# Expert weight loads in the MoE chunk loop moved from the sync queue to the scalar engine's queue

A Trainium2 kernel in raw Bass, reviewed for correctness before it was run.

## The reference

~~~python
import numpy as np
import jax
import jax.numpy as jnp
def _softmax(x, axis=-1):
    return jax.nn.softmax(x, axis=axis)
def _gelu(x):
    return jax.nn.gelu(x, approximate=True)
def _silu(x):
    return jax.nn.silu(x)
def _sigmoid(x):
    return jax.nn.sigmoid(x)
def _layernorm(x, axis=-1, eps=1e-05):
    m = jnp.mean(x, axis=axis, keepdims=True)
    v = jnp.var(x, axis=axis, keepdims=True)
    return (x - m) / jnp.sqrt(v + eps)
def _scatter_add(tgt, idx, src, axis=0):
    return tgt.at[idx].add(src)
def _segment_sum(src, seg, n):
    return jax.ops.segment_sum(src, seg, n)
kernel_name = 'mk_decoder_postln_d1_seqx_r4_542f23'
def setup_inputs(seed: int=0):
    np.random.seed(seed)
    _w = jnp.asarray
    def _rec_inputs():
        import jax
        import jax.numpy as jnp
        _rk = jax.random.key(seed)
        x = 7.22e-05 + 1 * jax.random.normal(jax.random.fold_in(_rk, 1), (8, 512, 256), jnp.float32)
        _lenS = 512 - jax.random.randint(jax.random.fold_in(_rk, 7), (8,), 0, max(1, 512 // 4) + 1, jnp.int32)
        _lenS2 = 512 - jax.random.randint(jax.random.fold_in(_rk, 8), (8,), 0, max(1, 512 // 4) + 1, jnp.int32)
        _ctx_1024P = jax.random.normal(jax.random.fold_in(_rk, 11), (8, 16, 256), jnp.float32)
        _ctx_1024c = jax.random.dirichlet(jax.random.fold_in(_rk, 511), 0.3 * jnp.ones((16,), jnp.float32), (8, 512))
        _ctx_1024t = jnp.einsum('bsk,bkd->bsd', _ctx_1024c, _ctx_1024P)
        _ctx_1024t = _ctx_1024t * jax.lax.rsqrt(jnp.mean(jnp.square(_ctx_1024t)) + 1e-12) * 0.953939
        ctx_1024 = 4.13588e-05 + 0.999923 * (_ctx_1024t + 0.3 * jax.random.normal(jax.random.fold_in(_rk, 611), (8, 512, 256), jnp.float32))
        return (x, ctx_1024)
    x, ctx_1024 = _rec_inputs()
    def _L0_attn_setup():
        import jax, jax.numpy as jnp
        import numpy as np
        EMBED_DIM = 256
        NUM_HEADS = 16
        HEAD_DIM = EMBED_DIM // NUM_HEADS
        ROPE_BASE = 10000.0
        def rotate_half(x):
            x1 = x[..., ::2]
            x2 = x[..., 1::2]
            return jnp.stack((-x2, x1), axis=-1).reshape(x.shape)
        def rope_tables(T, dim, dtype):
            inv_freq = 1.0 / ROPE_BASE ** (jnp.arange(0, dim, 2, dtype=jnp.float32) / dim)
            t = jnp.arange(T, dtype=jnp.float32)
            freqs = t[:, None] * inv_freq[None, :]
            emb = jnp.concatenate((freqs, freqs), axis=-1)
            return (jnp.cos(emb).astype(dtype), jnp.sin(emb).astype(dtype))
        key = jax.random.key(seed)
        kx, kq, ko = jax.random.split(key, 3)
        B, T, D = (2, 512, EMBED_DIM)
        x = jax.random.normal(kx, (B, T, D), dtype=jnp.float32)
        s = 1.0 / np.sqrt(D)
        Wqkv = jax.random.normal(kq, (D, 3 * D), dtype=jnp.float32) * s
        Wout = jax.random.normal(ko, (D, D), dtype=jnp.float32) * s
        return {'x': x, 'Wqkv': Wqkv, 'Wout': Wout}
    _L0_attn_all = _L0_attn_setup()
    _L0_attn_in = {k: v for k, v in _L0_attn_all.items() if k in ('Wqkv', 'Wout')}
    del _L0_attn_all
    def _L0_xattn_setup():
        import jax, jax.numpy as jnp
        import numpy as np
        from math import sqrt
        D_MODEL = 256
        N_HEAD = 16
        D_HEAD = D_MODEL // N_HEAD
        def _split_heads(x):
            B, L, D = x.shape
            return x.reshape(B, L, N_HEAD, D_HEAD).transpose(0, 2, 1, 3)
        key = jax.random.key(seed)
        ks = jax.random.split(key, 11)
        B, L = (4, 512)
        s = 1.0 / sqrt(D_MODEL)
        inp = {'q': jax.random.normal(ks[0], (B, L, D_MODEL), jnp.float32), 'k': jax.random.normal(ks[1], (B, L, D_MODEL), jnp.float32), 'v': jax.random.normal(ks[2], (B, L, D_MODEL), jnp.float32), 'w_q': jax.random.normal(ks[3], (D_MODEL, D_MODEL), jnp.float32) * s, 'b_q': jax.random.normal(ks[4], (D_MODEL,), jnp.float32) * s, 'w_k': jax.random.normal(ks[5], (D_MODEL, D_MODEL), jnp.float32) * s, 'b_k': jax.random.normal(ks[6], (D_MODEL,), jnp.float32) * s, 'w_v': jax.random.normal(ks[7], (D_MODEL, D_MODEL), jnp.float32) * s, 'b_v': jax.random.normal(ks[8], (D_MODEL,), jnp.float32) * s, 'w_o': jax.random.normal(ks[9], (D_MODEL, D_MODEL), jnp.float32) * s, 'b_o': jax.random.normal(ks[10], (D_MODEL,), jnp.float32) * s}
        return inp
    _L0_xattn_all = _L0_xattn_setup()
    _L0_xattn_in = {k: v for k, v in _L0_xattn_all.items() if k in ('w_q', 'b_q', 'w_k', 'b_k', 'w_v', 'b_v', 'w_o', 'b_o')}
    del _L0_xattn_all
    def _L0_ffn_setup():
        import math
        import jax, jax.numpy as jnp
        import numpy as np
        B, S, H = (4, 512, 256)
        E, K, I = (8, 2, 256)
        NSH = 2
        CF, RSF = (1.25, 1.0)
        key = jax.random.key(seed)
        ks = jax.random.split(key, 8)
        w = lambda k, sh: jax.random.normal(k, sh, dtype=jnp.float32) * 0.02
        return {'hidden_states': jax.random.normal(ks[0], (B, S, H), dtype=jnp.float32), 'gate_w': w(ks[1], (E, H)), 'we_gate': w(ks[2], (E, I, H)), 'we_up': w(ks[3], (E, I, H)), 'we_down': w(ks[4], (E, H, I)), 'ws_gate': w(ks[5], (NSH * I, H)), 'ws_up': w(ks[6], (NSH * I, H)), 'ws_down': w(ks[7], (H, NSH * I))}
    _L0_ffn_all = _L0_ffn_setup()
    _L0_ffn_in = {k: v for k, v in _L0_ffn_all.items() if k in ('gate_w', 'we_gate', 'we_up', 'we_down', 'ws_gate', 'ws_up', 'ws_down')}
    del _L0_ffn_all
    return {'x': x, 'ctx_1024': ctx_1024, 'L0_attn_Wqkv': _L0_attn_in['Wqkv'], 'L0_attn_Wout': _L0_attn_in['Wout'], 'L0_xattn_w_q': _L0_xattn_in['w_q'], 'L0_xattn_b_q': _L0_xattn_in['b_q'], 'L0_xattn_w_k': _L0_xattn_in['w_k'], 'L0_xattn_b_k': _L0_xattn_in['b_k'], 'L0_xattn_w_v': _L0_xattn_in['w_v'], 'L0_xattn_b_v': _L0_xattn_in['b_v'], 'L0_xattn_w_o': _L0_xattn_in['w_o'], 'L0_xattn_b_o': _L0_xattn_in['b_o'], 'L0_ffn_gate_w': _L0_ffn_in['gate_w'], 'L0_ffn_we_gate': _L0_ffn_in['we_gate'], 'L0_ffn_we_up': _L0_ffn_in['we_up'], 'L0_ffn_we_down': _L0_ffn_in['we_down'], 'L0_ffn_ws_gate': _L0_ffn_in['ws_gate'], 'L0_ffn_ws_up': _L0_ffn_in['ws_up'], 'L0_ffn_ws_down': _L0_ffn_in['ws_down']}
def reference(x, ctx_1024, L0_attn_Wqkv, L0_attn_Wout, L0_xattn_w_q, L0_xattn_b_q, L0_xattn_w_k, L0_xattn_b_k, L0_xattn_w_v, L0_xattn_b_v, L0_xattn_w_o, L0_xattn_b_o, L0_ffn_gate_w, L0_ffn_we_gate, L0_ffn_we_up, L0_ffn_we_down, L0_ffn_ws_gate, L0_ffn_ws_up, L0_ffn_ws_down):
    import jax
    import jax.numpy as jnp
    def _L0_attn_ref(x, Wqkv, Wout):
        import jax, jax.numpy as jnp
        import numpy as np
        EMBED_DIM = 256
        NUM_HEADS = 16
        HEAD_DIM = EMBED_DIM // NUM_HEADS
        ROPE_BASE = 10000.0
        def rotate_half(x):
            x1 = x[..., ::2]
            x2 = x[..., 1::2]
            return jnp.stack((-x2, x1), axis=-1).reshape(x.shape)
        def rope_tables(T, dim, dtype):
            inv_freq = 1.0 / ROPE_BASE ** (jnp.arange(0, dim, 2, dtype=jnp.float32) / dim)
            t = jnp.arange(T, dtype=jnp.float32)
            freqs = t[:, None] * inv_freq[None, :]
            emb = jnp.concatenate((freqs, freqs), axis=-1)
            return (jnp.cos(emb).astype(dtype), jnp.sin(emb).astype(dtype))
        B, T, D = x.shape
        H, hd = (NUM_HEADS, HEAD_DIM)
        qkv = x @ Wqkv
        q, k, v = jnp.split(qkv, 3, axis=-1)
        q = q.reshape(B, T, H, hd).transpose(0, 2, 1, 3)
        k = k.reshape(B, T, H, hd).transpose(0, 2, 1, 3)
        v = v.reshape(B, T, H, hd).transpose(0, 2, 1, 3)
        cos, sin = rope_tables(T, hd, x.dtype)
        cos = cos[None, None, :, :]
        sin = sin[None, None, :, :]
        q = q * cos + rotate_half(q) * sin
        k = k * cos + rotate_half(k) * sin
        scale = 1.0 / np.sqrt(hd).astype(np.float32)
        attn = jnp.einsum('bhtd,bhsd->bhts', q, k) * scale
        attn = jax.nn.softmax(attn, axis=-1)
        out = jnp.einsum('bhts,bhsd->bhtd', attn, v)
        out = out.transpose(0, 2, 1, 3).reshape(B, T, D)
        return out @ Wout
    def _L0_xattn_ref(q, k, v, w_q, b_q, w_k, b_k, w_v, b_v, w_o, b_o):
        import jax, jax.numpy as jnp
        import numpy as np
        from math import sqrt
        D_MODEL = 256
        N_HEAD = 16
        D_HEAD = D_MODEL // N_HEAD
        def _split_heads(x):
            B, L, D = x.shape
            return x.reshape(B, L, N_HEAD, D_HEAD).transpose(0, 2, 1, 3)
        qh = _split_heads(q @ w_q.T + b_q)
        kh = _split_heads(k @ w_k.T + b_k)
        vh = _split_heads(v @ w_v.T + b_v)
        scale = 1.0 / sqrt(D_HEAD)
        score = jnp.einsum('bhqd,bhkd->bhqk', qh, kh) * scale
        attn = jax.nn.softmax(score, axis=-1)
        out = jnp.einsum('bhqk,bhkd->bhqd', attn, vh)
        B, H, L, Dh = out.shape
        out = out.transpose(0, 2, 1, 3).reshape(B, L, D_MODEL)
        return out @ w_o.T + b_o
    def _L0_ffn_ref(hidden_states, gate_w, we_gate, we_up, we_down, ws_gate, ws_up, ws_down):
        import math
        import jax, jax.numpy as jnp
        import numpy as np
        B, S, H = (4, 512, 256)
        E, K, I = (8, 2, 256)
        NSH = 2
        CF, RSF = (1.25, 1.0)
        orig_shape = hidden_states.shape
        x = hidden_states.reshape(-1, H)
        N = x.shape[0]
        logits = x.astype(jnp.float32) @ gate_w.astype(jnp.float32).T
        scores = jax.nn.softmax(logits, axis=-1)
        topk_w, topk_idx = jax.lax.top_k(scores, K)
        topk_w = topk_w / (topk_w.sum(-1, keepdims=True) + 1e-20) * RSF
        capacity = math.ceil(CF * N * K / E)
        flat = topk_idx.reshape(-1)
        one_hot = jax.nn.one_hot(flat, E, dtype=jnp.int32)
        pos = jnp.cumsum(one_hot, axis=0) - 1
        pos_tok = jnp.take_along_axis(pos, flat[:, None], axis=1)[:, 0]
        keep = (pos_tok < capacity).reshape(N, K)
        topk_w = topk_w * keep.astype(topk_w.dtype)
        comb = jnp.zeros((N, E), jnp.float32).at[jnp.arange(N)[:, None], topk_idx].add(topk_w)
        g = jnp.einsum('nh,eih->nei', x, we_gate)
        u = jnp.einsum('nh,eih->nei', x, we_up)
        eo = jnp.einsum('nei,ehi->neh', jax.nn.silu(g) * u, we_down)
        y = jnp.einsum('neh,ne->nh', eo, comb)
        sh = jax.nn.silu(x @ ws_gate.T) * (x @ ws_up.T) @ ws_down.T
        return (y + sh).reshape(orig_shape)
    x = _layernorm(x + _L0_attn_ref(x, L0_attn_Wqkv, L0_attn_Wout), axis=-1)
    x = _layernorm(x + _L0_xattn_ref(x, ctx_1024, ctx_1024, L0_xattn_w_q, L0_xattn_b_q, L0_xattn_w_k, L0_xattn_b_k, L0_xattn_w_v, L0_xattn_b_v, L0_xattn_w_o, L0_xattn_b_o), axis=-1)
    x = _layernorm(x + _L0_ffn_ref(x, L0_ffn_gate_w, L0_ffn_we_gate, L0_ffn_we_up, L0_ffn_we_down, L0_ffn_ws_gate, L0_ffn_ws_up, L0_ffn_ws_down), axis=-1)
    return x
_drawn_inputs = setup_inputs
def setup_inputs(seed=0):
    import zlib
    import numpy as np
    out = dict(_drawn_inputs(seed))
    spreads = {}
    factors = {'L0_xattn_b_q': 4.585,
     'L0_xattn_b_k': 64.0,
     'L0_ffn_gate_w': 5.483,
     'L0_ffn_we_gate': 4.774,
     'L0_ffn_we_up': 4.721,
     'L0_ffn_we_down': 4.714,
     'L0_ffn_ws_gate': 4.644,
     'L0_ffn_ws_up': 4.579,
     'L0_ffn_ws_down': 4.582}
    for name, (base, spread) in spreads.items():
        noise = np.random.default_rng([zlib.crc32(name.encode()), seed]).standard_normal(out[name].shape)
        drawn = base * np.exp(spread * noise) if base else spread * noise
        out[name] = jnp.asarray(drawn.astype(out[name].dtype))
    for name, factor in factors.items():
        out[name] = (out[name] * factor).astype(out[name].dtype)
    return out
~~~

## The kernel before

This version passed the check below.

Parts that the change does not touch are left out, as marked.

~~~python
import concourse.bass as bass
from concourse import mybir
from contextlib import ExitStack
import numpy as np
F32 = mybir.dt.float32
F32R = mybir.dt.float32r
ALU = mybir.AluOpType
ACT = mybir.ActivationFunctionType
AX = mybir.AxisListType
P = 128
B, T, D = 8, 512, 256
H, HD = 16, 16
TT = T // P
FC = D // P
HG = 4
NG = H // HG
HM = H // FC
NSC, NMX = 2, 3
LEAD = 6
PV_AT = 2
JOB_AT = 3
STEPS = NG * TT
NMAX = H * TT
EPS = 1e-5
HI, LO = 0, 1
SLOTS = 4
WCOL = {n: i * D for i, n in enumerate(("q", "k", "v", "w0", "cq", "ck", "cv", "w1"))}
NW = len(WCOL) * D
FIRST, SECOND = 0, 1
SELF, CROSS = 0, 1
TASKS = {
# ... lines 32 to 46 left out
PER = {"q": 2, "k": 2, "v": 2, "ck": 2, "cv": 2, "xt": 2, "cq": 2, "nt0": 2, "nt1": 2, "w0": 2, "w1": 2,
       "ot0": TT, "ot1": TT, "nm0": NG, "nm1": NG, "x": 1, "c": 1}
ORDER = [task for half in (FIRST, SECOND) for s in sorted(TASKS[half]) for task in TASKS[half][s]
         if task[0] in PER and task[0] not in ("x", "c")]
assert len(ORDER) % 2 == 0
SPLIT = ("q", "k", "ck", "cq", "xt", "nt0", "nt1", "nm0", "nm1", "x", "c")
def exists(b):
    return not isinstance(b, int) or 0 <= b < B
def upto(kind, b, n):
    return b * PER[kind] + n + 1
def wait_alone(eng, s, value, met, least):
    value = value if isinstance(value, int) else eng.snap(eng.to_reg(value))
    eng.wait_ge(met, least)
    eng.wait_ge(s, value)
def attention_phase(nc, x, xT, cT, w_att, tables, b_cols, bo_rows, x2, hbm_self, hbm_ck, hbm_cq, slots_x):
    with ExitStack() as ctx:
        def sb(name, shape, dt=F32):
            return ctx.enter_context(nc.sbuf_tensor(name, shape, dt))
        def sem(name):
            return ctx.enter_context(nc.semaphore(name))
# ... lines 67 to 97 left out
        ps_sc = ctx.enter_context(nc.psum_tensor("ps_sc", [P, NSC, T], F32))
        ps_max = ctx.enter_context(nc.psum_tensor("ps_max", [P, NMX, T], F32))
        ps_out = ctx.enter_context(nc.psum_tensor("ps_out", [P, T], F32))
        ps_job = ctx.enter_context(nc.psum_tensor("ps_job", [P, 2, T], F32))
# ... lines 102 to 105 left out
        in_sem = {n: sem(f"{n}_in") for n in ("x", "c", "xin")}
        job_done = {k: sem(f"{k}_done") for k in PER if k not in ("x", "c")}
        read = {k: sem(f"{k}_read") for k in job_done}
        hi_done = {k: sem(f"{k}_hi") for k in SPLIT}
# ... lines 110 to 124 left out
        def instances(half, k):
# ... lines 126 to 130 left out
            h, p, prv = half, k, None
            while prv is None and not (isinstance(p, int) and p < -1):
                h, p = (SECOND, p - 1) if h == FIRST else (FIRST, p)
                prv = one(h, p)
# ... lines 135 to 160 left out
        def _(sp):
# ... lines 162 to 173 left out
            def stack(inst, before, g):
                a, b = inst
                m, rows = g // 2, slice(64 * (g % 2), 64 * (g % 2) + 64)
                if before:
                    free = before[1] * NMAX + 4 * TT * (g + 1)
                    free = free if isinstance(free, int) else sp.snap(sp.to_reg(free))
                if a == SELF:
                    sp.wait_ge(self_out[m], b * 16 + 16)
                else:
                    out_c = b * 16 + 16
                    out_c = out_c if isinstance(out_c, int) else sp.snap(sp.to_reg(out_c))
                    sp.wait_ge(ck_out, out_c)
                    sp.wait_ge(cq_out, out_c)
# ... lines 187 to 197 left out
            def load(name, dst, src, b, ready):
                if ready is not None:
                    wait_alone(sp, *ready, consts_dma, 48)
                sp.dma_start(dst, src[b, :, :, :]).then_inc(in_sem[name], 16)
            def half(h, k):
                cur, nxt, prv = instances(h, k)
                last = cur or prv
                if h == SECOND and isinstance(k, int) and k == -1:
                    sp.wait_ge(consts, 7)
                    sp.wait_ge(w_hi, 1)
# ... lines 208 to 217 left out
                for s in range(STEPS):
                    for kind, n, b in tasks(h, s, k):
                        if kind in ("nm0", "nm1"):
                            mrows(int(kind[2]), b, n)
                    if h == FIRST and s == 3 and exists(k - 1):
                        sp.wait_ge(lo_done["ck"], upto("ck", k - 1, 1))
# ... lines 224 to 242 left out
        def _(pool):
# ... lines 244 to 257 left out
            def half(h, k):
                for s in range(STEPS):
                    for kind, n, b in tasks(h, s, k):
# ... lines 261 to 275 left out
                        if kind in ("w0", "w1"):
                            a, at = int(kind[1]), slice(2 * n, 2 * n + 2)
                            pool.wait_ge(mv_done[a], b * TT + 2 * n + 2)
                            nc.gpsimd.tensor_tensor(rstd[:, at, :], mv[:, at, 1:2], eps[:, at, :], ALU.add) \
# ... lines 280 to 291 left out
        def _(act):
# ... lines 293 to 299 left out
            def split_hi(kind, b, n, out, value, bias=None):
                if kind in job_done and kind not in ("q", "k"):
                    act.wait_ge(job_done[kind], upto(kind, b, n))
                if bias is None:
# ... lines 304 to 316 left out
            def task(kind, n, b, cur, prv):
# ... lines 318 to 356 left out
                if kind in ("nm0", "nm1"):
                    a = int(kind[2])
                    if n >= 2:
                        mrow_wait((a, b), n - 2)
                    elif n == 1 and prv:
                        mrow_wait(prv, 3)
                    elif n == 0 and (cur or prv):
                        mrow_wait(cur or prv, 2)
                    split_hi(kind, b, n, mst[:, n % 2, HI, :], bank(kind, n)[0:HG * TT, 0:P])
            def half(h, k):
                cur, nxt, prv = instances(h, k)
                if h == FIRST and isinstance(k, int) and k == 0:
                    act.wait_ge(w_ready, 5)
                older = instances(prv[0], prv[1] + prv[0])[2] if prv else None
# ... lines 371 to 390 left out
        def _(dve):
# ... lines 392 to 417 left out
            def task(kind, n, b):
# ... lines 419 to 445 left out
                if kind in ("ot0", "ot1"):
                    a = int(kind[2])
                    heads = bank(kind, n).rearrange("p (h e) -> p h e", h=H)
                    if n == 0:
# ... lines 450 to 458 left out
                if kind in ("w0", "w1"):
                    a, at = int(kind[1]), slice(2 * n, 2 * n + 2)
                    if a == SELF:
                        dve.wait_ge(in_sem["xin"], b * 16 + 16)
                        wait_done(dve, roped["k"], "k", b + 1, 1)
                        if not exists(b + 1) and n == 0 and exists(b - 2):
                            dve.wait_ge(x2_out, (b - 2) * 16 + 16)
                    else:
                        dve.wait_ge(x1b_done, b * TT + 2 * n + 2)
                        if n == 0:
                            dve.wait_ge(ln_done[SELF], (b + 1 if exists(b + 1) else b) * TT + TT)
                        if n == 0 and not exists(b + 1) and exists(b - 1):
                            dve.wait_ge(x2_out, (b - 1) * 16 + 16)
                    dve.wait_ge(job_done[kind], upto(kind, b, n))
# ... lines 473 to 480 left out
                if kind in ("ln0", "ln1"):
                    a = int(kind[2])
                    if a == SELF:
                        wait_done(dve, job_done["xt"], "xt", b - 1, 1)
# ... lines 485 to 490 left out
            def half(h, k):
                cur, nxt, prv = instances(h, k)
                for s in range(STEPS):
# ... lines 494 to 496 left out
                    for j in range(HG):
                        if turn:
                            inst, n = turn[j]
                            maximum(inst, prv if inst is cur else cur or prv, n)
            every_period(dve, half)
        @block.tensor
        def _(pe):
# ... lines 504 to 540 left out
            def job(kind, n, b, k):
# ... lines 542 to 551 left out
                elif kind in ("ot0", "ot1"):
                    pe.wait_ge(oev_done[int(kind[2])], b * NG + NG)
                    for g in range(NG):
                        ins = nc.tensor.transpose(bank(kind, n)[:, P * g:P * g + P], ot[:, g, P * n:P * n + P], ident[:, :])
# ... lines 556 to 566 left out
                else:
                    a = int(kind[2])
                    pe.wait_ge(max_done[a], b * NMAX + (n + 1) * HG * TT)
                    ins = nc.tensor.transpose(bank(kind, n)[0:HG * TT, 0:P], nm[:, n % 2, :], ident[:, :])
# ... lines 571 to 608 left out
            def half(h, k):
                cur, nxt, prv = instances(h, k)
                if h == FIRST and isinstance(k, int) and k == 0:
                    pe.wait_ge(w_ready, 5)
                for s in range(STEPS):
                    ahead = [(inst, prv if inst is cur else cur or prv, n) for inst, n in maxima_of(s, cur, nxt)]
                    for j in range(HG):
                        if j == PV_AT:
# ... lines 617 to 629 left out
NE = 8
NSHARED = 2
EXPERTS = list(range(NE, NE + NSHARED)) + list(range(NE))
NX = len(EXPERTS)
I = 256
IC = I // P
CAP = -(-5 * B * T * 2 // (4 * NE))
PLACES = NE * CAP
CH = 256
CT = CH // P
NCH = CAP // CH
CHUNKS = NE * NCH
CLEAR = PLACES // (B * P)
# ... lines 643 to 645 left out
ROUTE_STEPS = 29
SELECTED = 16
CHOSEN = 19
TOKENS = B * T
ROW_W, ROW_N = D, D + NE
ROW = D + 2 * NE
PICKS = 3
KEPT = NCH
HELD = 3
EARLY = 2
JOBS = [(i, 0) for i in range(B)] + [(i, 1) for i in range(B - EARLY, B)] + [(i, 1) for i in range(B - EARLY)]
LATE = B + EARLY
MARGIN = 4
def moe_phase(nc, x2, slots_x, sums, w_moe, w_gate, index, numbers, out):
    with ExitStack() as ctx:
        def sb(name, shape, dt=F32):
            return ctx.enter_context(nc.sbuf_tensor(name, shape, dt))
        def sem(name):
            return ctx.enter_context(nc.semaphore(name))
        w1 = sb("we1", [P, 2, 3, FC, I], F32R)
        wraw = sb("weraw", [P, 2, 3, FC, I])
        wg = sb("wg", [P, 2, FC, NE], F32R)
        wgraw = sb("wgraw", [P, FC, NE])
# ... lines 669 to 701 left out
        with nc.sbuf_tensor("we", [P, 3, 2, 3, FC, I], F32R) as shared_room:
# ... lines 703 to 707 left out
        ps_gu = ctx.enter_context(nc.psum_tensor("ps_gu", [P, 4, T], F32))
        ps_dn = ctx.enter_context(nc.psum_tensor("ps_dn", [P, 2, T], F32))
        ps_t = ctx.enter_context(nc.psum_tensor("ps_t", [P, 2, T], F32))
        logits = ps_t[:, 1, 0:TT * NE].rearrange("p (t e) -> p t e", t=TT)
        counts = ps_t[:, 1, P:P + (TT + 1) * NE].rearrange("p (t e) -> p t e", e=NE)
        w_in = [sem("w_in0"), sem("w_in1")]
        wg_in, idx_in = sem("wg_in"), sem("idx_in")
        w_hi, w_lo, consts, ready = sem("we_hi"), sem("we_lo"), sem("consts2"), sem("ready")
        x_in = [sem(f"x2_in{q}") for q in range(HELD)]
        xt_done, xhi_done, xlo_done = sem("xt2_done"), sem("xhi_done"), sem("xlo_done")
# ... lines 718 to 733 left out
        out_done = sem("out_done")
        TURNS, NJ = B * FC, len(JOBS)
        PER_BLOCK = 16 * 2 * TT
        block = ctx.enter_context(nc.Block())
        def after(eng, s, value):
            if not (isinstance(value, int) and value <= 0):
                eng.wait_ge(s, value)
        def by_pairs(eng, count, body, unit=1):
            def pair(k):
                for j in range(2 * unit):
                    body(k, j)
            pair(0)
            if count > 4 * unit:
                with eng.Fori(1, count // (2 * unit) - 1) as k:
                    pair(k)
            pair(count // (2 * unit) - 1)
        def chunk_of(kk, j):
            return 2 * NCH * kk + j
        def is_chunk(g):
            return not isinstance(g, int) or 0 <= g < CHUNKS
        def of_job(j, c):
            return 2 * j + c + 1 + (CHUNKS if j >= LATE else 0)
        def of_chunk(g):
            return 2 * LATE + g + 1
        def split_next(kk, j):
            e, c = 2 * kk + j // NCH, j % NCH
            if c != 2 or (isinstance(e, int) and not 1 <= e < NE - 1):
                return None
            n = e + 1 + NSHARED
            par = (j // NCH + 1) % 2
            return n, par, (kk + 1 if par else kk + 2) + 1
        even_rows = sums[0:TOKENS, :].rearrange("(i t p) d -> i p t d", t=TT, p=P)
        odd_rows = x2[0:TOKENS, :].rearrange("(i t p) d -> i p t d", t=TT, p=P)
        @block.sync
        def _(sp):
            def load_block(i):
                sp.dma_start(xin[:, i % HELD, :, 0:D], odd_rows[i]).then_inc(x_in[i % HELD], 16)
            def load_weights(n, expert):
                sp.dma_start(wraw[:, n % 2, :, :, :], w_moe[expert]).then_inc(w_in[n % 2], 16)
            sp.dma_start(wgraw[:, :, :], w_gate).then_inc(wg_in, 16)
            load_block(0)
            load_weights(0, EXPERTS[0])
            sp.dma_start(idx[:, :, :, :], index).then_inc(idx_in, 16)
            sp.dma_start(tok[:, :, :], numbers[:, 0:TT, :]).then_inc(idx_in, 16)
            sp.dma_start(spare[:, :, :, :].rearrange("p c t o -> p (c t) o"), numbers[:, TT:, :]).then_inc(idx_in, 16)
            load_block(1)
            load_weights(1, EXPERTS[1])
            load_block(2)
            sp.wait_ge(w_lo, 1)
            load_weights(2, EXPERTS[2])
            for i in range(B):
                sp.wait_ge(ym_done, 2 * i + 2)
                sp.dma_start(even_rows[i], ym[:, i % MARGIN, :, :]).then_inc(sums_out[i % 2], 16)
                if i + HELD < B:
                    sp.wait_ge(scattered[i % HELD], PER_BLOCK * (i // HELD + 1))
                    load_block(i + HELD)
                if i < 3:
                    sp.wait_ge(w_lo, i + 2)
                    load_weights(i + 3, EXPERTS[i + 3])
                if i == 4:
                    for rows in (sums, x2):
                        sp.dma_start(rows[TOKENS:, :].rearrange("(p a) d -> p a d", p=P),
                                     zrow[:, :].unsqueeze(1).to_broadcast([P, CAP // P, D])).then_inc(spare_in, 16)
            def load_chunk(g, p):
                sp.dma_start(xs[:, p, :, :], slots_x[g]).then_inc(xs_in[p], 16)
            for i in range(B - HELD, B):
                sp.wait_ge(scattered[i % HELD], PER_BLOCK * (i // HELD + 1))
            load_chunk(0, 0)
            load_chunk(1, 1)
            def chunk(kk, j):
                g = chunk_of(kk, j)
                if is_chunk(g + 2):
                    wait_alone(sp, picked, PICKS * (g + 1), idx_in, 48)
                    wait_alone(sp, xt_done, TURNS + g + 1, idx_in, 48)
                    load_chunk(g + 2, j % 2)
                e = 2 * kk + j // NCH
                if j % NCH == 3 and (not isinstance(e, int) or 1 <= e < NE - 3):
                    wait_alone(sp, w_lo, e + 2 + NSHARED, idx_in, 48)
                    load_weights((j // NCH + 3) % 2, e + 3)
            by_pairs(sp, CHUNKS, chunk, NCH)
            def load_even(n):
                sp.dma_start(total(n), even_rows[JOBS[B + n][0]]).then_inc(even_in[n // 3], 16)
            def load_odd(n):
                sp.dma_start(xin[:, n % HELD, :, 0:D], odd_rows[JOBS[B + n][0]]).then_inc(odd_in[n % HELD], 16)
            for c in range(NCH):
                sp.wait_ge(added[c], 16 * CT * (NE - 1))
            sp.wait_ge(cdn_done, CHUNKS - NCH)
            for n in range(6):
                load_even(n)
            for c in range(NCH):
                sp.wait_ge(added[c], 16 * CT * NE)
            for n in range(HELD):
                load_odd(n)
            for n in range(6, B):
                load_even(n)
            for n in range(B):
                if n + HELD < B:
                    sp.wait_ge(both_done, n + 1)
                    load_odd(n + HELD)
                if n >= 2:
                    sp.wait_ge(norm_done, TT * (n - 1))
                    sp.dma_start(out[JOBS[B + n - 2][0], :, :, :], total(n - 2)).then_inc(out_done, 16)
            for n in range(B - 2, B):
                sp.wait_ge(norm_done, TT * (n + 1))
                sp.dma_start(out[JOBS[B + n][0], :, :, :], total(n)).then_inc(out_done, 16)
            sp.wait_ge(out_done, 16 * B)
        @block.gpsimd
        def _(pool):
            nc.gpsimd.memset(ident[:, :], 0.0).then_inc(consts, 1)
            nc.gpsimd.memset(before[:, :], 1.0).then_inc(consts, 1)
            nc.gpsimd.memset(ones[:, :], 1.0).then_inc(consts, 1)
            nc.gpsimd.memset(mhalf[:, :, :], -0.5).then_inc(consts, 1)
            nc.gpsimd.memset(eps[:, :, :], EPS).then_inc(consts, 1)
            nc.gpsimd.memset(zrow[:, :], 0.0).then_inc(consts, 1)
            nc.gpsimd.memset(xin[:, :, :, D:ROW], 0.0).then_inc(consts, 1)
            nc.gpsimd.memset(mone[:, :, :], -1.0).then_inc(consts, 1)
            pool.wait_ge(consts, 8)
            nc.gpsimd.affine_select(out=ident[:, :], in_=ident[:, :], compare_op=ALU.not_equal, fill=1.0,
                                    base=0, pattern=[[-1, P]], channel_multiplier=1).then_inc(consts, 1)
            nc.gpsimd.affine_select(out=before[:, :], in_=before[:, :], compare_op=ALU.is_gt, fill=0.0,
                                    base=0, pattern=[[1, P]], channel_multiplier=-1).then_inc(consts, 1)
            pool.wait_ge(consts, 10)
            rows_x = slots_x.rearrange("g p t d -> (g p t) d")
            for i in range(B):
                q = i % HELD
                pool.wait_ge(step_done, (i + 1) * ROUTE_STEPS)
                for t in range(TT):
                    for c in range(2):
                        nc.gpsimd.indirect_dma_start(
                            rows_x, bass.IndirectOffsetOnAxis(ap=scat[:, q, c, t:t + 1], axis=0), xin[:, q, t, :],
                            None, bounds_check=PLACES - 1, oob_is_err=False).then_inc(scattered[q], 16)
            def add(kk, j):
                g, c, e = chunk_of(kk, j), j % NCH, 2 * kk + j // NCH
                if c == 0 and is_chunk(g - 2 * NCH):
                    for n in range(NCH):
                        wait_alone(pool, added[n], 16 * CT * (e - 1), consts, 10)
                wait_alone(pool, picked, PICKS * (g + 1), consts, 10)
                wait_alone(pool, cy_done, CT * (g + 1), consts, 10)
                for t in range(CT):
                    nc.gpsimd.indirect_dma_start(
                        x2 if j // NCH else sums, bass.IndirectOffsetOnAxis(ap=dest[:, c, t:t + 1], axis=0),
                        ys[:, c, t, :], None, bounds_check=TOKENS + CAP - 1, oob_is_err=True, compute_op=ALU.add) \
                        .then_inc(added[c], 16)
            for q in range(2):
                pool.wait_ge(sums_out[q], 16 * (B // 2))
            pool.wait_ge(spare_in, 32)
            by_pairs(pool, CHUNKS, add, NCH)
            def both(n):
                pool.wait_ge(even_in[n // 3], 16 * (2 if n // 3 == 2 else 3))
                pool.wait_ge(odd_in[n % HELD], 16 * (n // HELD + 1))
                nc.gpsimd.tensor_tensor(total(n), total(n), xin[:, n % HELD, :, 0:D], ALU.add).then_inc(both_done, 1)
            for n in range(2):
                both(n)
            for n in range(B):
# ... lines 888 to 902 left out
        def _(act):
            act.wait_ge(wg_in, 16)
            nc.scalar.activation(wg[:, HI, :, :], wgraw[:, :, :], ACT.Copy).then_inc(w_hi, 1)
            def split_hi(at, par, loaded):
                act.wait_ge(w_in[par], 16 * loaded)
                nc.scalar.activation(weights[at][:, HI, :, :, :].rearrange("p a f i -> p (a f i)"),
                                     wraw[:, par, :, :, :].rearrange("p a f i -> p (a f i)"),
                                     ACT.Copy).then_inc(w_hi, 1)
            def x_hi(i, f):
# ... lines 912 to 924 left out
                act.wait_ge(h_done, of_job(j, c))
                if c == 0:
                    if j in (LATE, LATE + 1):
                        act.wait_ge(cdn_done, CHUNKS - 1 + j - LATE)
                    else:
                        after(act, dn_done, 2 * (j - 1))
                nc.scalar.activation(hf[:, j % 2, HI, c, :], h[:, c, :], ACT.Copy).then_inc(hhi_done, 1)
            def keep(j):
                for pair in range(2):
                    act.wait_ge(dn_done, 2 * j + pair + 1)
                    if pair == 0 and MARGIN <= j < B + MARGIN:
                        act.wait_ge(sums_out[j % 2], 16 * ((j - MARGIN) // 2 + 1))
                    if pair == 0 and j >= B + MARGIN:
                        act.wait_ge(total_done, j - MARGIN - B + 1)
                    nc.scalar.activation(ym[:, j % MARGIN, 2 * pair:2 * pair + 2, :].rearrange("p t d -> p (t d)"),
                                         ps_dn[:, pair, :], ACT.Copy).then_inc(ym_done, 1)
            for f in range(FC):
                x_hi(0, f)
            split_hi(0, 0, 1)
            scores(0)
            for i in range(B):
                if i + 1 < B:
                    x_hi(i + 1, 0)
                gate(i, 0)
                if i + 1 < B:
                    x_hi(i + 1, 1)
                h_hi(i, 0)
                gate(i, 1)
                h_hi(i, 1)
                if i + 1 < B:
                    scores(i + 1)
                    keep(i)
                if 1 <= i + 1 < 4:
                    split_hi(i + 1, (i + 1) % 2, (i + 1) // 2 + 1)
            for j in range(B, LATE):
                for c in range(IC):
                    gate(j, c)
                    h_hi(j, c)
                keep(j - 1)
            def chunk_hi(g, p):
                act.wait_ge(xt_done, TURNS + g + 1)
                if is_chunk(g - 2):
                    act.wait_ge(cgu_done, 2 * (g - 1))
                else:
                    act.wait_ge(gu_done, 4 * (LATE - 1 + g))
                nc.scalar.activation(xf[:, B - 2 + p, HI, :, 0:CH], ps_t[:, p, :].rearrange("p (f t) -> p f t", f=FC),
                                     ACT.Copy).then_inc(xhi_done, 1)
            def weigh(g, p, c, e):
                act.wait_ge(cdn_done, g + 1)
                act.wait_ge(picked, PICKS * (g + 1))
                after(act, added[c], 16 * CT * e)
                for t in range(CT):
                    nc.scalar.activation(ys[:, c, t, :], ps_dn[:, p, D * t:D * t + D], ACT.Copy,
                                         scale=cw[:, c, t, :]).then_inc(cy_done, 1)
            def chunk(kk, j):
                g, p = chunk_of(kk, j), j % 2
                if is_chunk(g - 2):
                    weigh(g - 2, p, (j - 2) % NCH, 2 * kk + (j - 2) // NCH)
                if is_chunk(g + 1):
                    chunk_hi(g + 1, 1 - p)
                act.wait_ge(cgu_done, 2 * g + 1)
                act.wait_ge(h_done, of_chunk(g - 2))
                nc.scalar.activation(sg[:, p, :], ps_gu[:, 2 * p, :], ACT.Silu).then_inc(silu_done, 1)
                act.wait_ge(h_done, of_chunk(g))
                if is_chunk(g - 2):
                    act.wait_ge(cdn_done, g - 1)
                else:
                    act.wait_ge(dn_done, 2 * (LATE - 1 + g))
                nc.scalar.activation(hf[:, p, HI, :, 0:CH], h[:, p, :].rearrange("p (c t) -> p c t", c=IC),
                                     ACT.Copy).then_inc(hhi_done, 1)
                nxt = split_next(kk, j)
                if nxt:
                    n, par, loaded = nxt
                    act.wait_ge(cdn_done, g - 2)
                    split_hi(2 + par, par, loaded)
            chunk_hi(0, 0)
            keep(LATE - 1)
            by_pairs(act, CHUNKS, chunk, NCH)
            def norm(n):
                act.wait_ge(rstd_done, 4 * n + 4)
                for t in range(TT):
                    nc.scalar.activation(total(n)[:, t, :], total(n)[:, t, :], ACT.Identity, scale=rstd[:, n % 2, t, :],
                                         bias=shift[:, n % 2, t, :]).then_inc(norm_done, 1)
            weigh(CHUNKS - 2, 0, NCH - 2, NE - 1)
            for j in range(LATE, NJ):
                for c in range(IC):
                    gate(j, c)
                    h_hi(j, c)
                    if j == LATE and c == 0:
                        weigh(CHUNKS - 1, 1, NCH - 1, NE - 1)
                if j > LATE:
                    keep(j - 1)
                for n in {13: (0, 1), 14: (2, 3), 15: (4,)}.get(j, ()):
                    norm(n)
            keep(NJ - 1)
            for n in range(5, B):
                norm(n)
        @block.vector
        def _(dve):
            nc.vector.memset(sel[:, TT, :], 0.0)
            nc.vector.memset(carry[:, :, :], 0.0).then_inc(ready, 1)
            dve.wait_ge(w_hi, 1)
            nc.vector.tensor_tensor(wg[:, LO, :, :], wgraw[:, :, :], wg[:, HI, :, :].bitcast(F32), ALU.subtract) \
                .then_inc(ready, 1)
            def split_lo(at, par, n):
                dve.wait_ge(w_hi, n + 2)
                nc.vector.tensor_tensor(weights[at][:, LO, :, :, :].rearrange("p a f i -> p (a f i)"),
                                        wraw[:, par, :, :, :].rearrange("p a f i -> p (a f i)"),
                                        weights[at][:, HI, :, :, :].rearrange("p a f i -> p (a f i)").bitcast(F32),
                                        ALU.subtract).then_inc(w_lo, 1)
            def x_lo(i, f):
                dve.wait_ge(xhi_done, i * FC + f + 1)
                nc.vector.tensor_tensor(xf[:, i, LO, f, :], ps_t[:, 0, :], xf[:, i, HI, f, :].bitcast(F32),
                                        ALU.subtract).then_inc(xlo_done, 1)
            for f in range(FC):
                x_lo(0, f)
            split_lo(0, 0, 0)
            dve.wait_ge(ready, 2)
            dve.wait_ge(idx_in, 48)
            v = nc.vector
            mx, total_e, inv, top1, j1, top2, j2, den = (r4[:, k, :, :] for k in range(8))
            shifted, e, s, eq, cand, rest, pos, past, weight = (r32[:, k, :, :] for k in range(9))
            one, two = (choice[:, c, :, :] for c in range(2))
            number, first_place = (idx[:, c, :, :] for c in range(2))
            def wide(a):
                return a.to_broadcast([P, TT, NE])
            def make_step(i, done):
                def step(ins):
                    done[0] += 1
                    ins.then_inc(step_done, 1)
                    dve.wait_ge(step_done, i * ROUTE_STEPS + done[0])
                return step
            def choose(i):
                done = [0]
                step = make_step(i, done)
                dve.wait_ge(logits_done, i + 1)
                step(v.tensor_reduce(mx, logits, axis=AX.X, op=ALU.max))
                v.tensor_tensor(shifted, logits, wide(mx), ALU.subtract).then_inc(shift_done, 1)
                dve.wait_ge(exp_done, i + 1)
                step(v.tensor_reduce(total_e, e, axis=AX.X, op=ALU.add))
                step(v.reciprocal(inv, total_e))
                step(v.tensor_tensor(s, e, wide(inv), ALU.mult))
                step(v.tensor_reduce(top1, s, axis=AX.X, op=ALU.max))
                step(v.tensor_tensor(eq, s, wide(top1), ALU.is_equal))
                step(v.tensor_tensor(cand, eq, number, ALU.mult))
                step(v.tensor_reduce(j1, cand, axis=AX.X, op=ALU.min))
                step(v.tensor_tensor(one, number, wide(j1), ALU.is_equal))
                step(v.scalar_tensor_tensor(out=rest, in0=one, scalar=-2.0, in1=s, op0=ALU.mult, op1=ALU.add))
                step(v.tensor_reduce(top2, rest, axis=AX.X, op=ALU.max))
                step(v.tensor_tensor(eq, rest, wide(top2), ALU.is_equal))
                step(v.tensor_tensor(cand, eq, number, ALU.mult))
# ... lines 1076 to 1148 left out
            def chunk_lo(g, p):
                dve.wait_ge(xhi_done, TURNS + g + 1)
                x_part = xf[:, B - 2 + p, :, :, 0:CH]
                nc.vector.tensor_tensor(x_part[:, LO, :, :], ps_t[:, p, :].rearrange("p (f t) -> p f t", f=FC),
                                        x_part[:, HI, :, :].bitcast(F32), ALU.subtract).then_inc(xlo_done, 1)
            def chunk(kk, j):
                g, p = chunk_of(kk, j), j % 2
                if is_chunk(g + 1):
                    pick(g + 1, 1 - p, (j + 1) % NCH, 2 * kk + (j + 1) // NCH, NCH * kk + (j + 1) // 2 + 1)
                    chunk_lo(g + 1, 1 - p)
                dve.wait_ge(silu_done, of_chunk(g))
# ... lines 1160 to 1163 left out
                nc.vector.tensor_tensor(hf[:, p, LO, :, 0:CH], h[:, p, :].rearrange("p (c t) -> p c t", c=IC),
                                        hf[:, p, HI, :, 0:CH].bitcast(F32), ALU.subtract).then_inc(hlo_done, 1)
                nxt = split_next(kk, j)
                if nxt:
                    n, par, loaded = nxt
                    split_lo(2 + par, par, n)
            pick(0, 0, 0, 0, 1)
            chunk_lo(0, 0)
# ... lines 1172 to 1192 left out
        def _(pe):
# ... lines 1194 to 1253 left out
            for i in range(B):
                if i + 1 < B:
                    turn(i + 1, 0)
                if i == 0:
                    pe.wait_ge(w_lo, 1)
                gate_up(i, 0)
                count(i)
# ... lines 1261 to 1278 left out
            def chunk_down(g, p, at):
# ... lines 1280 to 1288 left out
                ins.then_inc(cdn_done, 1)
            def chunk(kk, j):
                g, p, at = chunk_of(kk, j), j % 2, 2 + j // NCH
                if is_chunk(g + 1):
                    chunk_turn(g + 1, 1 - p, NCH * kk + (j + 1) // 2 + 1)
                pe.wait_ge(xlo_done, TURNS + g + 1)
                if j % NCH == 0:
                    pe.wait_ge(w_lo, 2 * kk + j // NCH + NSHARED + 1)
                for kind in range(2):
                    pe.wait_ge(h_done if kind else silu_done, of_chunk(g - 2))
# ... lines 1299 to 1303 left out
                if is_chunk(g - 1):
                    chunk_down(g - 1, 1 - p, 2 + (j - 1) % (2 * NCH) // NCH)
            pe.wait_ge(w_lo, 2)
            for j in range(B, LATE):
                for c in range(IC):
# ... lines 1309 to 1321 left out
SCRATCH = {"x2": [TOKENS + CAP, D], "hbm_self": [FC, P, SLOTS, T], "hbm_ck": [P, FC, 2, T], "hbm_cq": [P, FC, 2, T],
           "slots_x": [CHUNKS, P, CT, ROW], "sums": [TOKENS + CAP, D]}
def program(nc, ap, scratch, out):
    attention_phase(nc, ap["x"], ap["xT"], ap["cT"], ap["w_att"], ap["tables"], ap["b_cols"], ap["bo_rows"],
                    scratch["x2"], scratch["hbm_self"], scratch["hbm_ck"], scratch["hbm_cq"], scratch["slots_x"])
    moe_phase(nc, scratch["x2"], scratch["slots_x"], scratch["sums"], ap["w_moe"], ap["w_gate"], ap["index"],
              ap["numbers"], out)
def layout(inp):
# ... lines 1330 to 1341 left out
    def shared(a):
        return a.reshape(NSHARED, I, D)
    gate = np.concatenate([f["L0_ffn_we_gate"], shared(f["L0_ffn_ws_gate"])]).transpose(0, 2, 1)
    up = np.concatenate([f["L0_ffn_we_up"], shared(f["L0_ffn_ws_up"])]).transpose(0, 2, 1)
    down = np.concatenate([f["L0_ffn_we_down"].transpose(0, 2, 1), shared(f["L0_ffn_ws_down"].T)])
    w_moe = np.ascontiguousarray(np.stack([gate, up, down], axis=1).reshape(NX, 3, FC, P, I).transpose(0, 3, 1, 2, 4))
    return {
        "x": by_token(f["x"]), "xT": by_feature(f["x"]), "cT": by_feature(f["ctx_1024"]),
        "w_att": np.ascontiguousarray(w_all.reshape(FC, P, NW).transpose(1, 0, 2)),
        "tables": np.stack([np.cos(angle), np.sin(angle) * sign], axis=1).astype(np.float32),
        "b_cols": np.ascontiguousarray(np.stack([col(f[f"L0_xattn_b_{n}"]) for n in ("q", "k", "v")], axis=1)),
        "w_moe": w_moe, "w_gate": np.ascontiguousarray(f["L0_ffn_gate_w"].T.reshape(FC, P, NE).transpose(1, 0, 2)),
        "index": np.ascontiguousarray(np.broadcast_to(
            np.stack([np.arange(NE, dtype=np.float32) - NE, np.arange(NE, dtype=np.float32) * CAP])[:, None, :],
# ... lines 1356 to 1360 left out
def kernel(**inputs):
# ... lines 1362 to 1365 left out
    ap = {n: nc.dram_tensor(n, a.shape, F32, kind="ExternalInput").ap() for n, a in arrays.items()}
    out = nc.dram_tensor("out", [B, P, TT, D], F32, kind="ExternalOutput").ap()
    scratch = {n: nc.dram_tensor(n, s, F32, kind="Internal").ap() for n, s in SCRATCH.items()}
# ... lines 1369 to 1373 left out
~~~

## The change

During the expert chunks, the raw weights of experts 4 to 7 are now fetched by DMAs issued from the scalar engine instead of the sync engine. The sync engine's loop is left with the token chunks only, so waiting for a weight split no longer holds back the next `load_chunk`. The scalar engine issues each load at the end of the fourth chunk of an expert, once `w_lo` shows that the raw buffer of that parity has been split. Destination, parity and completion semaphore stay as they were.

~~~diff
--- before.py
+++ after.py
@@ -805,12 +805,8 @@
                 if is_chunk(g + 2):
                     wait_alone(sp, picked, PICKS * (g + 1), idx_in, 48)
                     wait_alone(sp, xt_done, TURNS + g + 1, idx_in, 48)
                     load_chunk(g + 2, j % 2)
-                e = 2 * kk + j // NCH
-                if j % NCH == 3 and (not isinstance(e, int) or 1 <= e < NE - 3):
-                    wait_alone(sp, w_lo, e + 2 + NSHARED, idx_in, 48)
-                    load_weights((j // NCH + 3) % 2, e + 3)
             by_pairs(sp, CHUNKS, chunk, NCH)
             def load_even(n):
                 sp.dma_start(total(n), even_rows[JOBS[B + n][0]]).then_inc(even_in[n // 3], 16)
             def load_odd(n):
@@ -996,8 +992,13 @@
                 if nxt:
                     n, par, loaded = nxt
                     act.wait_ge(cdn_done, g - 2)
                     split_hi(2 + par, par, loaded)
+                e = 2 * kk + j // NCH
+                if j % NCH == 3 and (not isinstance(e, int) or 1 <= e < NE - 3):
+                    act.wait_ge(w_lo, e + 2 + NSHARED)
+                    par = (j // NCH + 3) % 2
+                    nc.scalar.dma_start(wraw[:, par, :, :, :], w_moe[e + 3]).then_inc(w_in[par], 16)
             chunk_hi(0, 0)
             keep(LATE - 1)
             by_pairs(act, CHUNKS, chunk, NCH)
             def norm(n):
~~~

## The check

The check is the build for the chip, then a run in the instruction-level simulator with its race detector on. The run must end, and the outputs must be finite and agree with the reference within bounds. The ways it can end:

A. it passes
B. a data race: two accesses to the same memory (SBUF, PSUM or DRAM) that nothing orders, a PSUM bank conflict among them
C. a semaphore race: a wait that different increments can meet, or an increment or clear that is not ordered with a wait and can change what the wait sees
D. deadlock or hang: instructions wait on each other for ever, whether the build finds the cycle, the simulator stops, or the run times out
E. NaN or inf turns up in an output or on the way
F. wrong values: finite, but they differ from the reference by more than the check allows
G. a read of memory that was never written or still holds another tile's data, or an access out of bounds
H. the build refuses the kernel: no space, an operand or instruction that the hardware rules do not allow, or a check of the builder such as low-precision accumulation
I. the chip stops the program with an error

## The review, before the run

**Trips.** `CAP` is 1280, so `NCH` is 5 and `CHUNKS` is 40. `by_pairs(act, CHUNKS, chunk, NCH)` runs `kk` = 0, then a `Fori` over 1 and 2, then 3. The new block fires at e = 1 with an integer index, at e = 2, 3, 4, 5 inside the loop, and never for `kk` = 3. These are the trips the sync engine made. The e = 5 load of `w_moe[8]` is surplus but in bounds (`NX` is 10). It lands in `wraw[:, 0]`, which nobody reads again, and it existed before.

**`wraw` reuse.** The load at e writes parity (e+1)%2. The last user of that half is split n = e+3. `split_lo` raises `w_lo` to n+1 = e+4, and the block waits `w_lo, e + 2 + NSHARED`, which is e+4. `split_lo` itself waits `w_hi, n + 2`, so the scalar engine's own read is covered too. Safe.

**`w_in` counts.** Even n are 0, 2, 4 from sync and 6, 8 from scalar; odd n are 1, 3, 5 and then 7, 9. `split_next` asks for 3 loads at n = 4, 4 at n = 6 and 5 at n = 9, which agrees. The first scalar load on `w_in[0]` (n = 6) needs split 4 done. That split waited for 48, so two loads on one semaphore are never in flight together. No semaphore race, although two queues now feed it.

**Deadlock.** At chunk (e, 3) the scalar engine has already waited `h_done, of_chunk(g)`. The vector engine produces that after its `split_lo` of chunk (e, 2). So `w_lo` ≥ e+4 is met or about to be met, and it needs nothing the scalar engine still owes. Split 6 (e = 3) and split 9 (e = 6) wait for loads issued earlier in the scalar engine's own order. No cycle.

**Sync engine without the wait.** `load_chunk` keeps its `picked` and `xt_done` waits. `load_even` is held by `added` and `cdn_done, CHUNKS - NCH`, and the tensor engine waits `w_lo` before each expert. Nothing visible relied on the removed wait.

**Queue, shapes, numerics.** The Trainium skill's page on DMA bandwidth and descriptors says a plain copy issued from ACT is HWDGE, as from SP. Both sides keep their shape and are F32, so there is no cast. The arithmetic is unchanged.

**Least trusted place.** The wait and the copy have changed form. The old code used `wait_alone(sp, w_lo, e + 2 + NSHARED, idx_in, 48)`. That helper first snaps the value into a register, then waits on a semaphore already met, then on the real one. The redundant wait has no use for ordering. Its name suggests that it keeps a register-valued wait from being folded into the DMA that follows.

In the code shown, the helper guards loads whose DRAM address comes from the loop register (`src[b]`, `slots_x[g]`, `w_moe[e + 3]`) and the pool's indirect DMAs. Compute instructions on ACT take expression waits plainly, for example `act.wait_ge(cdn_done, g - 2)`. So does a plain sync wait such as `sp.wait_ge(lo_done["ck"], ...)`.

The new code writes `act.wait_ge(w_lo, e + 2 + NSHARED)` directly before `nc.scalar.dma_start(..., w_moe[e + 3])`. For `kk` = 1 and 2 both the wait value and the source address are register-valued, which is the pairing the helper avoids everywhere visible. No visible line shows an unguarded pairing that builds. If the rule behind the helper is an instruction limit on register operands, moving to ACT does not lift it, and the build stops in the `Fori` body. If the helper was only caution, the version passes, since every ordering above closes.

Chances: A 0.41, B 0.03, C 0.03, D 0.05, E 0.005, F 0.015, G 0.01, H 0.44, I 0.01.

Forecast: H

## The result

The version failed with a semaphore race.

~~~text
SemaphoreRace: The program ends on core 0 but no engine of the core is ordered after these semaphore increments. Wait for each on core 0 before the program ends (a plain Pool drain also waits for Pool's own DMAs):
  semaphore $201 w_in0: Activation (I-11026) (incremented it to 96)
~~~

## The repair

A later version passed the same check. Against the failing version:

~~~diff
--- before.py
+++ after.py
@@ -1000,18 +1000,20 @@
                     nc.scalar.dma_start(wraw[:, par, :, :, :], w_moe[e + 3]).then_inc(w_in[par], 16)
             chunk_hi(0, 0)
             keep(LATE - 1)
             by_pairs(act, CHUNKS, chunk, NCH)
             def norm(n):
                 act.wait_ge(rstd_done, 4 * n + 4)
                 for t in range(TT):
                     nc.scalar.activation(total(n)[:, t, :], total(n)[:, t, :], ACT.Identity, scale=rstd[:, n % 2, t, :],
                                          bias=shift[:, n % 2, t, :]).then_inc(norm_done, 1)
+            for par in range(2):
+                act.wait_ge(w_in[par], 16 * (6 - par))
             weigh(CHUNKS - 2, 0, NCH - 2, NE - 1)
             for j in range(LATE, NJ):
                 for c in range(IC):
                     gate(j, c)
                     h_hi(j, c)
                     if j == LATE and c == 0:
                         weigh(CHUNKS - 1, 1, NCH - 1, NE - 1)
                 if j > LATE:
                     keep(j - 1)
~~~

## Why

**The fault.** One weight load is issued whose completion no visible instruction waits for.

The condition `if j % NCH == 3 and (not isinstance(e, int) or 1 <= e < NE - 3):` filters only when `e` is a Python integer. `NE - 3` is 5.

- At `kk` = 0 it lets e = 1 through.
- In the `Fori` body, `kk` is a loop register, so the test passes for both halves. The trips `kk` = 1 and 2 give e = 2, 3, 4 and 5.
- At `kk` = 3 (e = 6 and 7) nothing fires.

That makes five loads. The one at e = 5 is surplus: it fetches `w_moe[8]`, a shared expert that was already loaded as n = 0.

**The counts.** On `w_in[0]` the sync engine loads n = 0, 2 and 4, which brings it to 48. The scalar engine adds loads at e = 1 (64), e = 3 (80) and e = 5 (96).

The only waits on `w_in` in the lines shown are in `split_hi`. Through `split_next`, the largest on parity 0 is for n = 8: e = 5, `kk` = 2, `loaded` = 5, so 80. There is no n = 10 to split, because `NX` is 10.

The increment to 96 is therefore never waited for. The message names that value, that semaphore and the Activation engine: `w_in0: Activation (I-11026) (incremented it to 96)`. The count puts it at `kk` = 2, j = 8.

On `w_in[1]` the loads n = 1, 3, 5 from sync, then e = 2 and e = 4, make 80. The split of n = 9 waits for 80, so the message does not list that semaphore.

**Why the change exposed it.** The earlier version issued the same surplus load from the sync engine, waited no further on `w_in[0]`, and passed. The sync engine goes on to issue more DMAs and ends with `sp.wait_ge(out_done, 16 * B)`.

In the MoE code shown, the scalar engine issues no DMA after the moved one. A likely reading is that the checker orders a DMA through a later, waited-for DMA of the same queue, which was lost in the move. The runs show that the move made the difference; they do not state the checker's rule.

**The repair.** The added loop runs `act.wait_ge(w_in[par], 16 * (6 - par))` after `by_pairs(act, CHUNKS, chunk, NCH)`. For `par` = 0 it waits for 96, which is the cure: the scalar engine cannot reach its end until the surplus load has landed. For `par` = 1 it waits for 80, which the same engine has already waited for in the split of n = 9, so by this count that wait adds no order.

This is a real ordering, not a way to hide the increment. The useless transfer itself remains. Not issuing the e = 5 load would remove the cause instead, for instance with a runtime condition or a peeled trip (not run).

**Closed by the runs.** The plain `act.wait_ge(w_lo, e + 2 + NSHARED)` before `nc.scalar.dma_start` with a register-valued address is unchanged in the version that passed. It was not a fault.

## On a chip

Wrong output is unlikely: the surplus load fills `wraw[:, 0]`, which no visible later line reads, and eleven more chunks and the remaining jobs follow it. No wait shown guarantees that it has landed at the end, though, and a late increment could disturb a later use of the semaphore; the Trainium skill's page on DMA bandwidth and descriptors asks that a DMA semaphore be 0 at first use. This rests on the code and that page; no chip run is shown.

## The review in hindsight

The review found the very load and dismissed it: "It lands in `wraw[:, 0]`, which nobody reads again, and it existed before." That settles the data but not the semaphore. "It existed before" assumed that the same DMA on another queue is ordered in the same way.

Its `w_in` count then left the load out ("6, 8 from scalar") and concluded "No semaphore race". Adding it gives six loads, 96, against a largest visible wait of 5 × 16 = 80 in `split_hi`, with the 5 from `split_next`. The final `sp.wait_ge(out_done, 16 * B)` follows later sync DMAs, and the scalar code shown has no counterpart; that difference was visible before any run.

The forecast rested on the name and form of `wait_alone`. The passing repair keeps the plain wait, so that suspicion was unfounded. The trip list, the `wraw` reuse and the absence of a deadlock were right.

## What to carry to other kernels

For each DMA semaphore, compare the final count with the largest wait on it, and include prefetches that a loop body issues one trip too far because its guard cannot test a register. A transfer whose data nobody reads still needs some engine of the core to be ordered after its semaphore increment before the program ends; a wait on it gives that. When a DMA moves to another engine's queue, look for what the checker may have taken as ordering its completion on the old queue, such as later DMAs and a final wait, since the new engine may lack it. On a chip a later DMA of the same queue does not in general order an earlier one's completion, so wait on the transfer's own semaphore.
